# A change to a kernel

A Trainium2 kernel in raw Bass for eight cores. Each change is traced through the code before it is run; then its result is given, and at the end why.

## The inputs

From the reference program:

~~~python
kernel_name = 'mk_adj_preln_d2_adj_r2_28f679'
~~~

The reference program's inputs, by name, type and shape, before any split over the cores:

~~~text
x: float32 [3327, 512]
adj: float32 [3327, 3327]
L0_gnn_weight: float32 [512, 512]
L0_gnn_bias: float32 [512]
L1_gnn_rel_pair_index: int32 [10000, 2]
L1_gnn_Wq: float32 [512, 512]
L1_gnn_bq: float32 [512]
L1_gnn_Wk: float32 [512, 512]
L1_gnn_bk: float32 [512]
~~~

## The kernel

This version passes the check below. Parts that the changes do not touch are left out, as marked.

~~~python
from contextlib import ExitStack
import concourse.bass as bass
import concourse.mybir as mybir
import numpy as np
ALU = mybir.AluOpType
ACT = mybir.ActivationFunctionType
AX = mybir.AxisListType
F32 = mybir.dt.float32
F16 = mybir.dt.float16
BF16 = mybir.dt.bfloat16
I32 = mybir.dt.int32
U32 = mybir.dt.uint32
CORES = 8
P = 128
BANK = 512
N, D = 3327, 512
C = D // P
T = -(-N // P)
NP = T * P
R = -(-N // CORES)
BLOCKS = [(b, min(P, R - b)) for b in range(0, R, P)]
FIRST_ROWS = [min(c * R, N - R) for c in range(CORES)]
HEADS = 8
DK = D // HEADS
PAIRS = 10000
EPS = 1e-5
PARTS = 4
PART_ROWS = P // PARTS
PART_COLS = D // PARTS
assert BLOCKS[-1][1] == PART_ROWS
MASKED = 1e30
SELF_SCORE = 1e-7
GROUP = P
GROUPS = NP // GROUP
H_SCALE = 8.0
ADJ_SCALE = 256.0
G_SCALE = 0.5
W_SCALE = 64.0
def spans(sizes):
    firsts = [sum(sizes[:k]) for k in range(len(sizes))]
    return list(zip(firsts, sizes)), [k for k, n in enumerate(sizes) for _ in range(n)]
LOADS, LOAD_OF = spans([1] * 8 + [2] * 9)
STEPS, STEP_OF = spans([1] * 8 + [2] * 9)
LEAD = 3
COUNTS = {9: (0, 2), 10: (2, 2), 11: (4, 2), 13: (6, 2), 14: (8, 2)}
LATE_COUNTS = [(10, 9), (19, 2), (21, 5)]
CHUNKS = [*COUNTS.values(), *LATE_COUNTS]
RING = 8
H_RING = 4
WARM_UP = 16
W_LOAD = 11
W_STEP = 11
W_OPS = 2
assert (len(STEPS) - W_STEP) * W_OPS == 3 * C
assert all(sum(n for _, n in parts) == T for parts in (LOADS, STEPS, CHUNKS))
def gnn_kernel(nc, dram):
    with ExitStack() as ctx:
        own = {
            "x1": ctx.enter_context(nc.sbuf_tensor("x1_own", [P, len(BLOCKS), D], F32)),
            "h2": ctx.enter_context(nc.sbuf_tensor("h2_own", [P, len(BLOCKS), D], F32)),
            "x1_last": ctx.enter_context(nc.sbuf_tensor("x1_last", [P, PART_COLS], F32)),
            "h2_last": ctx.enter_context(nc.sbuf_tensor("h2_last", [P, PART_COLS], F32)),
            "rstd": ctx.enter_context(nc.sbuf_tensor("rstd_own", [P, len(BLOCKS)], F32)),
            "flag": ctx.enter_context(nc.sbuf_tensor("flag", [1, 1], I32)),
        }
        psum = ctx.enter_context(nc.psum_tensor("psum", [P, 8, BANK], F32))
        own["h2_acc"] = [psum[:, bank, :] for bank in (2, 3, C)]
        stored = [ctx.enter_context(nc.semaphore(f"stored{b}")) for b in range(len(BLOCKS))]
        flag_made = ctx.enter_context(nc.semaphore("flag_made"))
        unpacked = ctx.enter_context(nc.semaphore("unpacked"))
        h2_kept = ctx.enter_context(nc.semaphore("h2_kept"))
        engines = (nc.sync, nc.gpsimd, nc.scalar, nc.vector, nc.tensor)
        finish_rows = own_rows(nc, dram, own, psum, stored, flag_made, ctx)
        for engine in engines:
            engine.br("rows_end")
        with nc.body("general_path"):
            for engine in engines:
                for b in range(len(BLOCKS)):
                    engine.wait_ge(stored[b], 16)
            last = len(BLOCKS) - 1
            for b in range(last):
                nc.vector.tensor_scalar(own["h2"][:, b, :], own["h2_acc"][b], own["rstd"][:, b:b + 1], None, ALU.mult)
            ins = nc.vector.tensor_scalar(own["h2_last"][:], own["h2_last"][:], own["rstd"][:, last:], None, ALU.mult)
            ins.then_inc(h2_kept, 1)
            for engine in engines:
                engine.wait_ge(h2_kept, 1)
            for name in ("x1", "h2"):
                for q in range(PARTS):
                    nc.sync.dma_start(own[name][0:PART_ROWS, len(BLOCKS) - 1, q * PART_COLS:(q + 1) * PART_COLS],
                                      own[name + "_last"][q * PART_ROWS:(q + 1) * PART_ROWS, :]).then_inc(unpacked, 16)
            for engine in engines:
                engine.wait_ge(unpacked, 16 * 2 * PARTS)
            with ExitStack() as full:
                h2_all = full.enter_context(nc.sbuf_tensor("h2_all", [P, T, D], F32))
                kT = full.enter_context(nc.sbuf_tensor("kT", [P, C, NP], F32))
# ... lines 96 to 100 left out
        for engine in engines:
            engine.wait_ge(flag_made, 1)
        ones_found = nc.values_load(own["flag"][0:1, 0:1], min_val=0, max_val=2 * P * T * R,
                                     skip_runtime_bounds_check_because="it is a sum over elements of adj")
        for engine in engines:
            engine.br_cond(ones_found > 0, "general_path", "rows_done")
        nc.switch_bb("rows_done")
        for b in range(len(BLOCKS)):
            nc.sync.wait_ge(stored[b], 16)
def own_rows(nc, dram, own, psum, stored, flag_made, ctx):
    with ExitStack() as buffers:
        def sb(name, shape, dt):
            return buffers.enter_context(nc.sbuf_tensor(name, shape, dt))
        def sem(name):
            return ctx.enter_context(nc.semaphore(name))
# ... lines 116 to 118 left out
        h_hi = sb("h_hi", [P, RING, D], F16)
        h_lo = sb("h_lo", [P, RING, D], F16)
        a_hi = sb("a_hi", [P, RING, R], F16)
        a_lo = sb("a_lo", [P, RING, R], F16)
        g_hi = sb("g_hi", [P, C, R], F16)
        g_lo = sb("g_lo", [P, C, R], F16)
        w_raw = sb("w_raw", [P, C, D], F32)
        w_hi = sb("w_hi", [P, C, D], F16)
        w_lo = sb("w_lo", [P, C, D], F16)
        bias = sb("bias", [P, D], F32)
        rows_out = sb("rows_out", [P, len(BLOCKS) - 1, D], F32)
        x1_last, h2_last = own["x1_last"], own["h2_last"]
        bias_last = sb("bias_last", [P, PART_COLS], F32)
        rows_last = sb("rows_last", [P, PART_COLS], F32)
        spread_last = sb("spread_last", [P, 6], F32)
        own_part = sb("own_part", [P, PARTS, 6], F32)
        spread_parts = sb("spread_parts", [P, PARTS + 1, 6], F32)
        same_row = sb("same_row", [P, P], F32)
        SETS = T + len(BLOCKS)
        bn6 = sb("bn6", [P, SETS, 2, 6], F32)
        mv = sb("mv", [P, SETS, 2], F32)
        turn = sb("turn", [P, T, 2], F32)
        rstd = sb("rstd", [P, T], F32)
        line = sb("line", [P, T, 2], F32)
        minus_mean = sb("minus_mean", [P, len(BLOCKS)], F32)
        rstd_own = own["rstd"]
        minus_half = sb("minus_half", [P, max(n for _, n in STEPS)], F32)
        zeros = sb("zeros", [P, D], F16)
        sign = sb("sign", [P, max(n for _, n in CHUNKS), R], BF16)
        ones_seen = sb("ones_seen", [P, len(CHUNKS)], F32)
        ones_of_row = sb("ones_of_row", [P, 1], F32)
        ones = sb("ones", [P, 1], F32)
        minus_limit = sb("minus_limit", [P, 1], F32)
        g_acc = [psum[:, c, 0:R] for c in range(C)]
        h32 = [psum[:, C + k, :] for k in range(H_RING)]
        flag_acc = psum[0:1, 0, 0:1]
        h2_acc = own["h2_acc"]
        LAST = len(BLOCKS) - 1
        ROW_ORDER = [0, LAST, *range(1, LAST)]
        PLACE = {b: k for k, b in enumerate(ROW_ORDER)}
        HALF_COLS = [slice(0, D // 2), slice(D // 2, D)]
        HALF_ROWS = [slice(0, R // 2), slice(R // 2, R)]
        last_product = psum[:, C + LAST, 0:PART_COLS]
        spread_acc = psum[:, 1, 0:(PARTS + 1) * 6]
        def part(q):
            return slice(q * PART_ROWS, (q + 1) * PART_ROWS), slice(q * PART_COLS, (q + 1) * PART_COLS)
        def product(b):
            return psum[:, C + b, :]
        x_in = [sem(f"x_in{g}") for g in range(len(LOADS))]
        adj_in = [sem(f"adj_in{g}") for g in range(len(LOADS))]
        w_in = sem("w_in")
        bias_in = sem("bias_in")
        last_in = sem("last_in")
        part_zeroed = sem("part_zeroed")
        own_part_made = sem("own_part_made")
        same_row_made = sem("same_row_made")
        parts_spread = sem("parts_spread")
        parts_joined = sem("parts_joined")
        constants = sem("constants")
        zeros_made = sem("zeros_made")
        spread_done = sem("spread_done")
        var_done = sem("var_done")
        eps_zeroed = sem("eps_zeroed")
        eps_laid = sem("eps_laid")
        scale_laid = sem("scale_laid")
        mean_turned = sem("mean_turned")
        rstd_done = sem("rstd_done")
        half_made = sem("half_made")
        stat_done = sem("stat_done")
        first_h_made = sem("first_h_made")
# ... lines 189 to 195 left out
        g_hi_made = sem("g_hi_made")
        g_lo_made = sem("g_lo_made")
        w_scaled = sem("w_scaled")
        w_hi_made = sem("w_hi_made")
# ... lines 200 to 204 left out
        rows_made = [sem(f"rows_made{b}") for b in range(len(BLOCKS))]
        act_counted = sem("act_counted")
# ... lines 207 to 209 left out
        ones_total = sem("ones_total")
        def load_first_x(engine, half):
            cols = HALF_COLS[half]
            engine.dma_start(x[:, 0, cols], dram["x_own"][:, 0, cols]).then_inc(x_in[0], 16)
        def load_first_adj(engine, half):
            cols = HALF_ROWS[half]
            engine.dma_start(adjT[:, 0, cols], dram["adjT_own"][:, 0, cols]).then_inc(adj_in[0], 16)
        def load_x(g):
            first, n = LOADS[g]
            nc.sync.dma_start(x[:, first:first + n, :], dram["x_own"][:, first:first + n, :]).then_inc(x_in[g], 16)
        def load_adj(g):
            first, n = LOADS[g]
            nc.sync.dma_start(adjT[:, first:first + n, :], dram["adjT_own"][:, first:first + n, :]
                              ).then_inc(adj_in[g], 16)
        def sync_loads(sp):
            load_first_x(sp, 0)
            load_first_adj(sp, 0)
            load_x(1)
            for g in range(1, len(LOADS)):
                if g + 1 < len(LOADS):
                    load_x(g + 1)
                load_adj(g)
                if g == W_LOAD:
                    sp.dma_start(w_raw[:], dram["w0"]).then_inc(w_in, 16)
            sp.dma_start(bias[:], dram["b0"].rearrange("(a d) -> a d", a=1).broadcast_to([P, D])
                         ).then_inc(bias_in, 16)
            for q in range(PARTS):
                of, cols = part(q)
                sp.dma_start(x1_last[of, :], dram["x_own"][0:PART_ROWS, LAST, cols]).then_inc(last_in, 16)
                sp.dma_start(bias_last[of, :], dram["b0"].rearrange("(a d) -> a d", a=1)[:, cols].broadcast_to(
                    [PART_ROWS, PART_COLS])).then_inc(last_in, 16)
        def sync_stores(sp):
            first, rows = BLOCKS[-1]
            sp.wait_ge(rows_made[LAST], 1)
            sp.dma_start(dram["out"][first:first + rows, :].rearrange("r (q j) -> q r j", q=PARTS), rows_last[:]
                         ).then_inc(stored[LAST], 16)
            for b, (first, rows) in enumerate(BLOCKS[:-1]):
                sp.wait_ge(rows_made[b], 1)
                sp.dma_start(dram["out"][first:first + rows, :], rows_out[0:rows, b, :]).then_inc(stored[b], 16)
        def scales(pool, s):
            t, n = STEPS[s]
            of = slice(t, t + n)
            pool.wait_ge(var_done, s + 1)
            nc.gpsimd.tensor_scalar(turn[:, of, 1], mv[:, of, 0], -H_SCALE, 1.0, ALU.mult, ALU.mult
                                    ).then_inc(mean_turned, 1)
            nc.gpsimd.tensor_tensor(rstd[:, of], mv[:, of, 1], minus_half[:, 0:n], ALU.pow).then_inc(rstd_done, 1)
            pool.wait_ge(mean_turned, s + 1)
            pool.wait_ge(rstd_done, s + 1)
            nc.gpsimd.tensor_tensor(line[:, of, :], turn[:, of, :],
                                    rstd[:, of].rearrange("p (n a) -> p n a", a=1).broadcast_to([P, n, 2]), ALU.mult
                                    ).then_inc(stat_done, 1)
        def row_scales(pool, b):
            pool.wait_ge(var_done, len(STEPS) + PLACE[b] + 1)
            if b < LAST:
                nc.gpsimd.tensor_scalar(minus_mean[:, b:b + 1], mv[:, T + b, 0:1], -1.0, 1.0, ALU.mult, ALU.mult
                                        ).then_inc(mean_turned, 1)
            nc.gpsimd.tensor_tensor(rstd_own[:, b:b + 1], mv[:, T + b, 1:2], minus_half[:, 0:1], ALU.pow
                                    ).then_inc(rstd_done, 1)
        def pool_tiles(pool):
            def split_weight(k, part):
                if part == 0:
                    pool.wait_ge(w_in, 16)
                    nc.gpsimd.tensor_scalar(w_raw[:, k, :], w_raw[:, k, :], W_SCALE, 1.0, ALU.mult, ALU.mult
                                            ).then_inc(w_scaled, 1)
                elif part == 1:
                    pool.wait_ge(w_scaled, k + 1)
                    nc.gpsimd.tensor_scalar(w_hi[:, k, :], w_raw[:, k, :], 1.0, 1.0, ALU.mult, ALU.mult
# ... lines 277 to 281 left out
            nc.gpsimd.memset(minus_half[:], -0.5).then_inc(half_made, 1)
            nc.gpsimd.memset(same_row[:], 0.0).then_inc(same_row_made, 1)
            for k, d in enumerate(range(1 - PARTS, PARTS)):
                pool.wait_ge(same_row_made, k + 1)
# ... lines 286 to 297 left out
            for b in range(LAST):
                nc.gpsimd.tensor_tensor(x1[:, b, :], x[:, b, :], bias[:], ALU.add).then_inc(bias_added, 1)
            pool.wait_ge(last_in, 16 * 2 * PARTS)
            nc.gpsimd.tensor_tensor(x1_last[:], x1_last[:], bias_last[:], ALU.add).then_inc(bias_added, 1)
        def pool_rows(pool):
            for b in ROW_ORDER:
                row_scales(pool, b)
        act_counts = [0]
        def count_ones(act, chunk):
            first, n = chunk
            if act_counts[0] > 0:
                act.wait_ge(act_counted, act_counts[0])
            k = CHUNKS.index(chunk)
            nc.scalar.activation(sign[:, 0:n, :], adjT[:, first:first + n, :], ACT.Sign, bias=minus_limit[:],
                                 accum_out=ones_seen[:, k:k + 1]).then_inc(act_counted, 1)
            act_counts[0] += 1
        def act_tiles(act):
            def make_h(t):
                act.wait_ge(stat_done, STEP_OF[t] + 1)
                if t >= H_RING:
                    act.wait_ge(h_lo_made, STEP_OF[t - H_RING] + 1)
                nc.scalar.activation(h32[t % H_RING], x[:, t, :], ACT.Relu, bias=line[:, t, 1:2],
                                     scale=line[:, t, 0:1]).then_inc(h_made, 1)
            def ring_free(t, n):
                if t >= RING:
                    act.wait_ge(tile_used, STEP_OF[t + n - 1 - RING] + 1)
            def h_high(s):
                t, n = STEPS[s]
                ring_free(t, n)
                act.wait_ge(h_made, t + n - 1)
                bank, slot = C + t % H_RING, t % RING
                nc.scalar.activation(h_hi[:, slot:slot + n, :], psum[:, bank:bank + n, :], ACT.Copy
                                     ).then_inc(h_hi_made, 1)
            def adj_high(s):
                t, n = STEPS[s]
                ring_free(t, n)
                for g in range(LOAD_OF[t], LOAD_OF[t + n - 1] + 1):
                    act.wait_ge(adj_in[g], 16 if g > 0 else 16 * len(HALF_ROWS))
                slot = t % RING
                nc.scalar.activation(a_hi[:, slot:slot + n, :], adjT[:, t:t + n, :], ACT.Copy,
                                     scale=ADJ_SCALE).then_inc(a_hi_made, 1)
            load_first_x(act, 1)
            load_first_adj(act, 1)
            act.wait_ge(constants, 1)
            nc.scalar.activation(sign[:, 0, 0:1], ones[:], ACT.Copy)
            adj_high(0)
            act.wait_ge(stat_done, 1)
            nc.scalar.activation(h_hi[:, 0, :], x[:, 0, :], ACT.Relu, bias=line[:, 0, 1:2],
                                 scale=line[:, 0, 0:1]).then_inc(h_hi_made, 1)
            for s, (t, n) in enumerate(STEPS):
                if s > 0:
                    adj_high(s)
                    for k in range(t, t + n):
                        make_h(k)
                    h_high(s)
                if s in COUNTS:
                    count_ones(act, COUNTS[s])
            count_ones(act, LATE_COUNTS[0])
            for c in range(C):
                act.wait_ge(g_done, c + 1)
                nc.scalar.activation(g_hi[:, c, :], g_acc[c], ACT.Copy,
                                     scale=G_SCALE / (ADJ_SCALE * H_SCALE)).then_inc(g_hi_made, 1)
        def act_rows(act):
            act.wait_ge(act_counted, len(CHUNKS) - 2)
            nc.scalar.activation(sign[:, 0, 0:1], ones[:], ACT.Copy).then_inc(act_warm, 1)
            act.wait_ge(act_warm, 1)
            for b in range(LAST):
                if b + 1 < LAST:
                    count_ones(act, LATE_COUNTS[b + 1])
                act.wait_ge(mean_turned, len(STEPS) + b + 1)
                nc.scalar.activation(h2_acc[b], x1[:, b, :], ACT.Relu, bias=minus_mean[:, b:b + 1]).then_inc(h2_made, 1)
        def dve_tiles(dve):
            def x_spread(t):
                dve.wait_ge(x_in[LOAD_OF[t]], 16 if t > 0 else 16 * len(HALF_COLS))
                nc.vector.bn_stats(bn6[:, t, 0, :], x[:, t, :]).then_inc(spread_done, 1)
            def x_variances(s):
                first, n = STEPS[s]
                dve.wait_ge(spread_done, first + n)
                for k in range(first, first + n):
                    ins = nc.vector.bn_aggr(mv[:, k, :], bn6[:, k].rearrange("p a n -> p (a n)"))
                ins.then_inc(var_done, 1)
            def adj_low(s):
                t, n = STEPS[s]
                slot = t % RING
                dve.wait_ge(a_hi_made, s + 1)
                nc.vector.scalar_tensor_tensor(out=a_lo[:, slot:slot + n, :], in0=adjT[:, t:t + n, :],
                                               scalar=ADJ_SCALE, in1=a_hi[:, slot:slot + n, :], op0=ALU.mult,
                                               op1=ALU.subtract).then_inc(a_lo_made, 1)
            def first_h():
                dve.wait_ge(stat_done, 1)
                nc.vector.tensor_scalar(h32[0], x[:, 0, :], mv[:, 0, 0:1], line[:, 0, 0:1], ALU.subtract, ALU.mult
                                        ).then_inc(first_h_made, 1)
            def first_h_low():
                dve.wait_ge(h_hi_made, 1)
                dve.wait_ge(first_h_made, 1)
                nc.vector.scalar_tensor_tensor(out=h_lo[:, 0, :], in0=h32[0], scalar=0.0, in1=h_hi[:, 0, :],
                                               op0=ALU.max, op1=ALU.subtract).then_inc(h_lo_made, 1)
            def h_low(s):
                t, n = STEPS[s]
                bank, slot = C + t % H_RING, t % RING
                dve.wait_ge(h_hi_made, s + 1)
                dve.wait_ge(h_made, t + n - 1)
                nc.vector.tensor_tensor(h_lo[:, slot:slot + n, :], psum[:, bank:bank + n, :],
                                        h_hi[:, slot:slot + n, :], ALU.subtract).then_inc(h_lo_made, 1)
            nc.vector.memset(zeros[:], 0.0).then_inc(zeros_made, 1)
            nc.vector.memset(ones[:], 1.0)
            nc.vector.memset(minus_limit[:], 2.0 ** -24 - 1.0).then_inc(constants, 1)
            nc.vector.memset(bn6[:, :, 1, :], 0.0).then_inc(eps_zeroed, 1)
            nc.vector.memset(spread_parts[:, PARTS, :], 0.0).then_inc(eps_zeroed, 1)
            nc.vector.memset(own_part[:], 0.0).then_inc(part_zeroed, 1)
            dve.wait_ge(eps_zeroed, 2)
            nc.vector.memset(bn6[:, :, 1, 2], EPS * D)
            nc.vector.memset(spread_parts[:, PARTS, 2:3], EPS * D / PARTS).then_inc(eps_laid, 1)
            dve.wait_ge(part_zeroed, 1)
            for q in range(PARTS):
                ins = nc.vector.memset(own_part[part(q)[0], q, :], 1.0)
            ins.then_inc(own_part_made, 1)
            x_spread(0)
            dve.wait_ge(eps_laid, 1)
            x_variances(0)
            adj_low(0)
            x_spread(1)
            x_variances(1)
            first_h()
            x_spread(2)
            first_h_low()
            x_variances(2)
            spread_steps = 3
            for s in range(1, len(STEPS)):
                last = sum(STEPS[s]) - 1
                ahead = [q for q in range(spread_steps, len(STEPS)) if STEPS[q][0] <= last + LEAD]
                spread_steps += len(ahead)
# ... lines 430 to 438 left out
        def dve_rows(dve):
            links = [0]
            def linked(ins):
                links[0] += 1
                ins.then_inc(link, 1)
                dve.wait_ge(link, links[0])
            def add_product(b):
                linked(nc.vector.scalar_tensor_tensor(out=x1[:, b, :], in0=product(b), scalar=1.0 / (G_SCALE * W_SCALE),
                                                      in1=x1[:, b, :], op0=ALU.mult, op1=ALU.add))
            def row_variances(b):
                dve.wait_ge(product_done, b + 1)
                add_product(b)
                linked(nc.vector.bn_stats(bn6[:, T + b, 0, :], x1[:, b, :]))
                nc.vector.bn_aggr(mv[:, T + b, :], bn6[:, T + b].rearrange("p a n -> p (a n)")).then_inc(var_done, 1)
            def add_rows(b):
                dve.wait_ge(h2_made, b + 1)
                dve.wait_ge(rstd_done, len(STEPS) + PLACE[b] + 1)
                nc.vector.scalar_tensor_tensor(out=rows_out[:, b, :], in0=h2_acc[b], scalar=rstd_own[:, b:b + 1],
                                               in1=x1[:, b, :], op0=ALU.mult, op1=ALU.add).then_inc(rows_made[b], 1)
            for c in range(C):
                dve.wait_ge(g_hi_made, c + 1)
                nc.vector.scalar_tensor_tensor(out=g_lo[:, c, :], in0=g_acc[c], scalar=G_SCALE / (ADJ_SCALE * H_SCALE),
                                               in1=g_hi[:, c, :], op0=ALU.mult,
                                               op1=ALU.subtract).then_inc(g_lo_made, 1)
            dve.wait_ge(bias_added, len(BLOCKS))
            dve.wait_ge(last_done, 1)
            linked(nc.vector.scalar_tensor_tensor(out=x1_last[:], in0=last_product, scalar=1.0 / (G_SCALE * W_SCALE),
                                                  in1=x1_last[:], op0=ALU.mult, op1=ALU.add))
            linked(nc.vector.bn_stats(spread_last[:], x1_last[:]))
            dve.wait_ge(own_part_made, 1)
            nc.vector.tensor_tensor(spread_parts[:, 0:PARTS, :],
                                    spread_last[:].rearrange("p (a n) -> p a n", a=1).broadcast_to([P, PARTS, 6]),
                                    own_part[:], ALU.mult).then_inc(parts_spread, 1)
            row_variances(0)
            dve.wait_ge(parts_joined, 1)
            nc.vector.bn_aggr(mv[:, T + LAST, :], spread_acc).then_inc(var_done, 1)
            dve.wait_ge(var_done, len(STEPS) + PLACE[LAST] + 1)
            linked(nc.vector.tensor_scalar(h2_last[:], x1_last[:], mv[:, T + LAST, 0:1], 0.0, ALU.subtract, ALU.max))
            row_variances(1)
            dve.wait_ge(rstd_done, len(STEPS) + PLACE[LAST] + 1)
            nc.vector.scalar_tensor_tensor(out=rows_last[:], in0=h2_last[:], scalar=rstd_own[:, LAST:], in1=x1_last[:],
                                           op0=ALU.mult, op1=ALU.add).then_inc(rows_made[LAST], 1)
            row_variances(2)
            dve.wait_ge(act_counted, len(CHUNKS))
            nc.vector.tensor_reduce(ones_of_row[:], ones_seen[:], AX.X, ALU.add).then_inc(ones_summed, 1)
            for b in range(LAST):
                add_rows(b)
            dve.wait_ge(ones_total, 1)
            nc.vector.tensor_scalar(flag[0:1, 0:1], flag_acc, float(P * T * R), None, ALU.add).then_inc(flag_made, 1)
        def pe_products(pe):
            def times_high(t, c):
                hi = h_hi[:, t % RING, c * P:(c + 1) * P]
                nc.tensor.matmul(g_acc[c], hi, a_hi[:, t % RING, :], start=(t == 0), stop=False)
                nc.tensor.matmul(g_acc[c], hi, a_lo[:, t % RING, :], start=False, stop=False)
            def times_low(t, c):
                return nc.tensor.matmul(g_acc[c], h_lo[:, t % RING, c * P:(c + 1) * P], a_hi[:, t % RING, :],
                                        start=False, stop=(t == T - 1))
            pe.wait_ge(zeros_made, 1)
            for _ in range(WARM_UP):
                nc.tensor.matmul(psum[:, 0, :], zeros[:, 0:P], zeros[:], start=True, stop=True)
            for s, (t, n) in enumerate(STEPS):
                pe.wait_ge(h_hi_made, s + 1)
                pe.wait_ge(a_lo_made, s + 1)
# ... lines 502 to 512 left out
                        for k in range(t, t + n):
                            mm = times_low(k, c)
                        mm.then_inc(g_done, 1)
            pe.wait_ge(w_lo_made, C)
            def high_times_weight(b):
                first, rows = BLOCKS[b]
                for k in range(C):
                    if b == 0:
                        pe.wait_ge(g_hi_made, k + 1)
                    hi = g_hi[:, k, first:first + rows]
                    nc.tensor.matmul(product(b), hi, w_hi[:, k, :], start=(k == 0), stop=False)
                    nc.tensor.matmul(product(b), hi, w_lo[:, k, :], start=False, stop=False)
            def low_times_weight(b):
                first, rows = BLOCKS[b]
                for k in range(C):
                    mm = nc.tensor.matmul(product(b), g_lo[:, k, first:first + rows], w_hi[:, k, :], start=False,
                                          stop=(k == C - 1))
                mm.then_inc(product_done, 1)
            high_times_weight(0)
            first, rows = BLOCKS[LAST]
            for k in range(C):
                pe.wait_ge(g_lo_made, k + 1)
                for g, w in ((g_hi, w_hi), (g_hi, w_lo), (g_lo, w_hi)):
                    for q in range(PARTS):
                        of, cols = part(q)
                        mm = nc.tensor.matmul(last_product[of, :], g[:, k, first:first + rows], w[:, k, cols],
                                              start=(k == 0 and w is w_hi and g is g_hi),
                                              stop=(k == C - 1 and g is g_lo))
            mm.then_inc(last_done, 1)
            low_times_weight(0)
            high_times_weight(1)
            pe.wait_ge(same_row_made, 2 * PARTS)
            pe.wait_ge(parts_spread, 1)
            nc.tensor.matmul(spread_acc, same_row[:], spread_parts[:].rearrange("p q n -> p (q n)"), start=True, stop=True
                             ).then_inc(parts_joined, 1)
            low_times_weight(1)
            high_times_weight(2)
            low_times_weight(2)
            pe.wait_ge(constants, 1)
            pe.wait_ge(ones_summed, 1)
            nc.tensor.matmul(flag_acc, ones_of_row[:], ones[:], start=True, stop=True).then_inc(ones_total, 1)
        sync_loads(nc.sync)
        pool_tiles(nc.gpsimd)
        act_tiles(nc.scalar)
        dve_tiles(nc.vector)
        pe_products(nc.tensor)
        def finish_rows():
            sync_stores(nc.sync)
            pool_rows(nc.gpsimd)
            act_rows(nc.scalar)
            dve_rows(nc.vector)
        return finish_rows
def all_keys(nc, dram, psum, h2_all, kT):
    HALF = T // 2
    assert T % 2 == 0
    with ExitStack() as ctx:
        def sb(name, shape, dt):
            return ctx.enter_context(nc.sbuf_tensor(name, shape, dt))
        def sem(name):
            return ctx.enter_context(nc.semaphore(name))
# ... lines 573 to 580 left out
        row = sb("all_row", [P, D], F32)
        h2T = sb("all_h2T", [P, C, P], F32)
        bn6 = sb("all_bn6", [P, 6], F32)
        mv = sb("all_mv", [P, 2], F32)
# ... lines 585 to 599 left out
        var_done = sem("all_var_done")
# ... lines 601 to 615 left out
        def _(sp):
# ... lines 617 to 619 left out
            sp.dma_start(bk[:], dram["bk"]).then_inc(inputs_in, 16)
            sp.dma_start(bias[:], dram["b0"].rearrange("(a d) -> a d", a=1).broadcast_to([P, D])).then_inc(inputs_in, 16)
            for j in range(GROUPS):
                for half in range(2):
# ... lines 624 to 631 left out
        def _(pool):
# ... lines 633 to 637 left out
            steps = [0]
            def step(ins):
                steps[0] += 1
                ins.then_inc(pool_step, 1)
                pool.wait_ge(pool_step, steps[0])
            pool.wait_ge(ident_made, 1)
            for s in range(2 * T):
                pool.wait_ge(var_done, s + 1)
                nc.gpsimd.tensor_scalar(minus_mean[:], mv[:, 0:1], -1.0, 1.0, ALU.mult, ALU.mult)
                step(nc.gpsimd.tensor_scalar(var_eps[:], mv[:, 1:2], EPS, 1.0, ALU.add, ALU.mult))
# ... lines 648 to 654 left out
        @block.scalar
        def _(act):
            for t in range(T):
                act.wait_ge(stat_done, t + 1)
                nc.scalar.activation(h[:, t, :], h[:, t, :], ACT.Relu, bias=nmr[:], scale=rstd[:]).then_inc(h_made, 1)
            for j in range(GROUPS):
                act.wait_ge(half_used, 2 * (j + 1))
                if j > 0:
                    act.wait_ge(row_done, j * GROUP // P)
                for c in range(C):
                    ins = nc.scalar.activation(gT[:, c, :], g_acc[c], ACT.Copy)
                ins.then_inc(g_kept, 1)
                for t in range(j * GROUP // P, (j + 1) * GROUP // P):
                    act.wait_ge(stat_done, T + t + 1)
                    nc.scalar.activation(h2_all[:, t, :], row[:], ACT.Relu, bias=nmr[:], scale=rstd[:]).then_inc(h2_made, 1)
                    act.wait_ge(h2_turned, t + 1)
                    if t > 0:
                        act.wait_ge(k_done, t)
                    nc.scalar.activation(h2T[:].rearrange("p c n -> p (c n)"), turned, ACT.Copy).then_inc(h2T_kept, 1)
        @block.vector
        def _(dve):
            def spreads(values, s):
                nc.vector.bn_stats(bn6[:], values).then_inc(spread, 1)
                dve.wait_ge(spread, s + 1)
                if s > 0:
                    dve.wait_ge(stat_done, s)
                nc.vector.bn_aggr(mv[:], bn6[:]).then_inc(var_done, 1)
                dve.wait_ge(var_done, s + 1)
            dve.wait_ge(x_in, 16)
            for t in range(T):
                spreads(h[:, t, :], t)
            dve.wait_ge(inputs_in, 16 * 4)
            for t in range(T):
# ... lines 688 to 695 left out
                for c in range(C):
                    ins = nc.vector.tensor_scalar(kT[:, c, t * P:(t + 1) * P], k_acc[:, c * P:(c + 1) * P],
                                                  bk[:, c:c + 1], None, ALU.add)
                ins.then_inc(k_kept, 1)
        @block.tensor
        def _(pe):
# ... lines 702 to 738 left out
def attention(nc, dram, own, psum, h2_all, kT, stored):
    ENTRY_ROWS = max(r for r in range(1, P + 1) if PAIRS % r == 0)
    ENTRY_COLS = PAIRS // ENTRY_ROWS
    COLS = [(c, min(BANK, NP - c)) for c in range(0, NP, BANK)]
    BATCHES = [(j, min(BANK // P, T - j)) for j in range(0, T, BANK // P)]
    assert R * N + PAIRS < 1 << 24
    with ExitStack() as ctx:
        def sb(name, shape, dt):
            return ctx.enter_context(nc.sbuf_tensor(name, shape, dt))
        def sem(name):
            return ctx.enter_context(nc.semaphore(name))
# ... lines 750 to 769 left out
        listed_dram = nc.dram_tensor("listed_pairs", [R * N + PAIRS, 1], F32).ap()
        listed_rows = listed_dram[0:R * N, :].rearrange("(r c) a -> r (c a)", c=N)
        turned, q_acc, out_acc = psum[:, 0, :], psum[:, 1, :], psum[:, 4, :]
        def dots(head, k):
            return psum[:, 2 + (head * len(COLS) + k) % 2, :]
# ... lines 775 to 801 left out
        def _(sp):
# ... lines 803 to 811 left out
            for b, (first, rows) in enumerate(BLOCKS):
# ... lines 813 to 816 left out
                sp.wait_ge(result_made, b + 1)
                sp.wait_ge(stored[b], 16)
                sp.dma_start(dram["out"][first:first + rows, :], result[0:rows, :]).then_inc(result_stored, 16)
            sp.wait_ge(result_stored, 16 * len(BLOCKS))
        @block.gpsimd
        def _(pool):
            nc.gpsimd.iota(column[:], pattern=[[1, NP]], base=0, channel_multiplier=0,
                           allow_small_or_imprecise_dtypes=True)
            nc.gpsimd.iota(spare[:], pattern=[[1, ENTRY_COLS]], base=R * N, channel_multiplier=ENTRY_COLS,
                           allow_small_or_imprecise_dtypes=True).then_inc(iota_made, 1)
            nc.gpsimd.memset(found[:], 1.0)
            nc.gpsimd.memset(ident[:], 0.0).then_inc(ident_step, 1)
# ... lines 829 to 840 left out
        @block.scalar
        def _(act):
            for b, (first, rows) in enumerate(BLOCKS):
                for head in range(HEADS):
                    act.wait_ge(top_made, b * HEADS + head + 1)
                    nc.scalar.activation(score[0:rows, :], score[0:rows, :], ACT.Exp, bias=minus_top[0:rows], scale=1.0,
                                         accum_out=total[0:rows]).then_inc(exp_done, 1)
        @block.vector
        def _(dve):
            links = [0]
            def linked(ins):
                links[0] += 1
                ins.then_inc(link, 1)
                dve.wait_ge(link, links[0])
            last = BLOCKS[-1][1]
# ... lines 856 to 875 left out
            for b, (first, rows) in enumerate(BLOCKS):
# ... lines 877 to 885 left out
                for c in range(C):
                    ins = nc.vector.tensor_scalar(qT[:, c, of], q_acc[:, c * P:c * P + rows], bq[:, c:c + 1], None, ALU.add)
                ins.then_inc(q_kept, 1)
                dve.wait_ge(masks_in, 32 * (b + 1))
                bias_b, scale_b, score_b, mean_b = (wide[of, :] for wide in (bias_of, scale_of, score, factor))
# ... lines 891 to 899 left out
                for head in range(HEADS):
# ... lines 901 to 907 left out
                    linked(nc.vector.tensor_reduce(top[of], score_b, AX.X, ALU.max))
                    nc.vector.tensor_scalar(minus_top[of], top[of], -1.0, None, ALU.mult).then_inc(top_made, 1)
                    dve.wait_ge(exp_done, heads_before + 1)
                    linked(nc.vector.reciprocal(share[of], total[of]))
# ... lines 912 to 916 left out
                    else:
                        ins = nc.vector.scalar_tensor_tensor(out=mean_b, in0=score_b, scalar=share[of], in1=mean_b,
                                                             op0=ALU.mult, op1=ALU.add)
                    ins.then_inc(factor_made, 1)
                    dve.wait_ge(factor_made, heads_before + 1)
                for g, (j, n) in enumerate(BATCHES):
# ... lines 923 to 927 left out
                if b > 0:
                    dve.wait_ge(result_stored, 16 * b)
                nc.vector.tensor_tensor(result[of, :], out_acc[of, :], x1[of, b, :], ALU.add).then_inc(result_made, 1)
        @block.tensor
        def _(pe):
# ... lines 933 to 935 left out
            for b, (first, rows) in enumerate(BLOCKS):
# ... lines 937 to 951 left out
                for head in range(HEADS):
                    c, lanes = head * DK // P, slice(head * DK % P, head * DK % P + DK)
                    for k, (col, n) in enumerate(COLS):
# ... lines 955 to 957 left out
                        nc.tensor.matmul(dots(head, k)[0:rows, 0:n], qT[lanes, c, 0:rows], kT[lanes, c, col:col + n],
                                         start=True, stop=True).then_inc(dots_done, 1)
                pe.wait_ge(factor_made, (b + 1) * HEADS)
                for g, (j, n) in enumerate(BATCHES):
# ... lines 962 to 974 left out
def build_program():
    nc = bass.Bass("TRN2", target_bir_lowering=False)
    shapes = {
        "x_own": ([P, T, D], F32), "adjT_own": ([P, T, R], F32), "w0": ([P, C, D], F32), "b0": ([D], F32),
        "x_all": ([P, T, D], F32), "adjT_all": ([GROUPS, P, T, GROUP], F32), "adj_own": ([R, N], F32),
        "own_nodes": ([P, len(BLOCKS) + 1], I32), "pairs": ([PAIRS, 2], I32), "wqT": ([P, C, D], F32),
        "bq": ([P, C], F32), "wkT": ([P, C, D], F32), "bk": ([P, C], F32),
    }
    dram = {n: nc.dram_tensor(n, s, dt, kind="ExternalInput").ap() for n, (s, dt) in shapes.items()}
    dram["out"] = nc.dram_tensor("out", [R, D], F32, kind="ExternalOutput").ap()
    gnn_kernel(nc, dram)
    return nc
def by_partition(a):
    return np.ascontiguousarray(a.reshape(-1, P, a.shape[1]).transpose(1, 0, 2))
# ... lines 989 to 1004 left out
    for first in FIRST_ROWS:
# ... lines 1006 to 1015 left out
~~~

## The check

Each version is built for the chip and then run in the instruction-level simulator with its race detector on. The run must end, and the outputs must be finite and agree with the reference within bounds. A version can fail by a data race, a semaphore race, a deadlock, NaN or inf, wrong values, a read of memory that it has not written, or a refusal by the build. The simulator fills memory that was never written with NaN and refuses most reads of bytes that still belong to an earlier tile. The race detector takes semaphore waits and drains, with what follows from them, as order. Queue order serves between TensorE's matmuls and transposes, except in the row-tile case below; on another engine it does not order a compute instruction's write after an earlier compute instruction's read, whatever the distance. It also counts as data races, when nothing orders them, two engines on one PSUM bank and 32-partition quadrant, reads included; two matmuls from different row tiles of one tiling mode into one bank and quadrant; and two Pool instructions in which different Q7 cores both read or both write the same 16 partitions, the cores being counted from each operand's start partition. A wait on an engine's compute instruction covers its earlier compute instructions. Most reads of SBUF or PSUM bytes last written under another tensor's name are refused, padding included.

## Change 1, to the kernel above

~~~diff
--- before.py
+++ after.py
@@ -43,7 +43,7 @@
 STEPS, STEP_OF = spans([1] * 8 + [2] * 9)
 LEAD = 3
 COUNTS = {9: (0, 2), 10: (2, 2), 11: (4, 2), 13: (6, 2), 14: (8, 2)}
-LATE_COUNTS = [(10, 9), (19, 2), (21, 5)]
+LATE_COUNTS = [(10, 9), (19, 7)]
 CHUNKS = [*COUNTS.values(), *LATE_COUNTS]
 RING = 8
 H_RING = 4
@@ -131,8 +131,7 @@
         bias_last = sb("bias_last", [P, PART_COLS], F32)
         rows_last = sb("rows_last", [P, PART_COLS], F32)
         spread_last = sb("spread_last", [P, 6], F32)
-        own_part = sb("own_part", [P, PARTS, 6], F32)
-        spread_parts = sb("spread_parts", [P, PARTS + 1, 6], F32)
+        eps_part = sb("eps_part", [P, 6], F32)
         same_row = sb("same_row", [P, P], F32)
         SETS = T + len(BLOCKS)
         bn6 = sb("bn6", [P, SETS, 2, 6], F32)
@@ -159,7 +158,7 @@
         HALF_COLS = [slice(0, D // 2), slice(D // 2, D)]
         HALF_ROWS = [slice(0, R // 2), slice(R // 2, R)]
         last_product = psum[:, C + LAST, 0:PART_COLS]
-        spread_acc = psum[:, 1, 0:(PARTS + 1) * 6]
+        spread_acc = psum[:, 1, 0:(PARTS + 1) * 6].rearrange("p (q n) -> p q n", n=6)
         def part(q):
             return slice(q * PART_ROWS, (q + 1) * PART_ROWS), slice(q * PART_COLS, (q + 1) * PART_COLS)
         def product(b):
@@ -169,8 +168,6 @@
         w_in = sem("w_in")
         bias_in = sem("bias_in")
         last_in = sem("last_in")
-        part_zeroed = sem("part_zeroed")
-        own_part_made = sem("own_part_made")
         same_row_made = sem("same_row_made")
         parts_spread = sem("parts_spread")
         parts_joined = sem("parts_joined")
@@ -238,14 +235,17 @@
                 sp.dma_start(x1_last[of, :], dram["x_own"][0:PART_ROWS, LAST, cols]).then_inc(last_in, 16)
                 sp.dma_start(bias_last[of, :], dram["b0"].rearrange("(a d) -> a d", a=1)[:, cols].broadcast_to(
                     [PART_ROWS, PART_COLS])).then_inc(last_in, 16)
+        def store_block(engine, b):
+            first, rows = BLOCKS[b]
+            engine.wait_ge(rows_made[b], 1)
+            engine.dma_start(dram["out"][first:first + rows, :], rows_out[0:rows, b, :]).then_inc(stored[b], 16)
         def sync_stores(sp):
             first, rows = BLOCKS[-1]
             sp.wait_ge(rows_made[LAST], 1)
             sp.dma_start(dram["out"][first:first + rows, :].rearrange("r (q j) -> q r j", q=PARTS), rows_last[:]
                          ).then_inc(stored[LAST], 16)
-            for b, (first, rows) in enumerate(BLOCKS[:-1]):
-                sp.wait_ge(rows_made[b], 1)
-                sp.dma_start(dram["out"][first:first + rows, :], rows_out[0:rows, b, :]).then_inc(stored[b], 16)
+            for b in range(LAST - 1):
+                store_block(sp, b)
         def scales(pool, s):
             t, n = STEPS[s]
             of = slice(t, t + n)
@@ -358,14 +358,15 @@
                 nc.scalar.activation(g_hi[:, c, :], g_acc[c], ACT.Copy,
                                      scale=G_SCALE / (ADJ_SCALE * H_SCALE)).then_inc(g_hi_made, 1)
         def act_rows(act):
-            act.wait_ge(act_counted, len(CHUNKS) - 2)
+            act.wait_ge(act_counted, len(CHUNKS) - 1)
             nc.scalar.activation(sign[:, 0, 0:1], ones[:], ACT.Copy).then_inc(act_warm, 1)
             act.wait_ge(act_warm, 1)
             for b in range(LAST):
-                if b + 1 < LAST:
-                    count_ones(act, LATE_COUNTS[b + 1])
                 act.wait_ge(mean_turned, len(STEPS) + b + 1)
                 nc.scalar.activation(h2_acc[b], x1[:, b, :], ACT.Relu, bias=minus_mean[:, b:b + 1]).then_inc(h2_made, 1)
+                if b == 0:
+                    count_ones(act, LATE_COUNTS[1])
+            store_block(act, LAST - 1)
         def dve_tiles(dve):
             def x_spread(t):
                 dve.wait_ge(x_in[LOAD_OF[t]], 16 if t > 0 else 16 * len(HALF_COLS))
@@ -403,15 +404,10 @@
             nc.vector.memset(ones[:], 1.0)
             nc.vector.memset(minus_limit[:], 2.0 ** -24 - 1.0).then_inc(constants, 1)
             nc.vector.memset(bn6[:, :, 1, :], 0.0).then_inc(eps_zeroed, 1)
-            nc.vector.memset(spread_parts[:, PARTS, :], 0.0).then_inc(eps_zeroed, 1)
-            nc.vector.memset(own_part[:], 0.0).then_inc(part_zeroed, 1)
+            nc.vector.memset(eps_part[:], 0.0).then_inc(eps_zeroed, 1)
             dve.wait_ge(eps_zeroed, 2)
             nc.vector.memset(bn6[:, :, 1, 2], EPS * D)
-            nc.vector.memset(spread_parts[:, PARTS, 2:3], EPS * D / PARTS).then_inc(eps_laid, 1)
-            dve.wait_ge(part_zeroed, 1)
-            for q in range(PARTS):
-                ins = nc.vector.memset(own_part[part(q)[0], q, :], 1.0)
-            ins.then_inc(own_part_made, 1)
+            nc.vector.memset(eps_part[:, 2:3], EPS * D / PARTS).then_inc(eps_laid, 1)
             x_spread(0)
             dve.wait_ge(eps_laid, 1)
             x_variances(0)
@@ -461,17 +457,13 @@
                                                in1=g_hi[:, c, :], op0=ALU.mult,
                                                op1=ALU.subtract).then_inc(g_lo_made, 1)
             dve.wait_ge(bias_added, len(BLOCKS))
+            row_variances(0)
             dve.wait_ge(last_done, 1)
             linked(nc.vector.scalar_tensor_tensor(out=x1_last[:], in0=last_product, scalar=1.0 / (G_SCALE * W_SCALE),
                                                   in1=x1_last[:], op0=ALU.mult, op1=ALU.add))
-            linked(nc.vector.bn_stats(spread_last[:], x1_last[:]))
-            dve.wait_ge(own_part_made, 1)
-            nc.vector.tensor_tensor(spread_parts[:, 0:PARTS, :],
-                                    spread_last[:].rearrange("p (a n) -> p a n", a=1).broadcast_to([P, PARTS, 6]),
-                                    own_part[:], ALU.mult).then_inc(parts_spread, 1)
-            row_variances(0)
+            nc.vector.bn_stats(spread_last[:], x1_last[:]).then_inc(parts_spread, 1)
             dve.wait_ge(parts_joined, 1)
-            nc.vector.bn_aggr(mv[:, T + LAST, :], spread_acc).then_inc(var_done, 1)
+            nc.vector.bn_aggr(mv[:, T + LAST, :], spread_acc.rearrange("p q n -> p (q n)")).then_inc(var_done, 1)
             dve.wait_ge(var_done, len(STEPS) + PLACE[LAST] + 1)
             linked(nc.vector.tensor_scalar(h2_last[:], x1_last[:], mv[:, T + LAST, 0:1], 0.0, ALU.subtract, ALU.max))
             row_variances(1)
@@ -525,13 +517,15 @@
             def low_times_weight(b):
                 first, rows = BLOCKS[b]
                 for k in range(C):
+                    if b == 0:
+                        pe.wait_ge(g_lo_made, k + 1)
                     mm = nc.tensor.matmul(product(b), g_lo[:, k, first:first + rows], w_hi[:, k, :], start=False,
                                           stop=(k == C - 1))
                 mm.then_inc(product_done, 1)
             high_times_weight(0)
+            low_times_weight(0)
             first, rows = BLOCKS[LAST]
             for k in range(C):
-                pe.wait_ge(g_lo_made, k + 1)
                 for g, w in ((g_hi, w_hi), (g_hi, w_lo), (g_lo, w_hi)):
                     for q in range(PARTS):
                         of, cols = part(q)
@@ -539,11 +533,14 @@
                                               start=(k == 0 and w is w_hi and g is g_hi),
                                               stop=(k == C - 1 and g is g_lo))
             mm.then_inc(last_done, 1)
-            low_times_weight(0)
             high_times_weight(1)
             pe.wait_ge(same_row_made, 2 * PARTS)
             pe.wait_ge(parts_spread, 1)
-            nc.tensor.matmul(spread_acc, same_row[:], spread_parts[:].rearrange("p q n -> p (q n)"), start=True, stop=True
+            pe.wait_ge(eps_laid, 1)
+            for q in range(PARTS):
+                of = part(q)[0]
+                nc.tensor.matmul(spread_acc[:, q, :], same_row[of, :], spread_last[of, :], start=True, stop=True)
+            nc.tensor.matmul(spread_acc[:, PARTS, :], same_row[:], eps_part[:], start=True, stop=True
                              ).then_inc(parts_joined, 1)
             low_times_weight(1)
             high_times_weight(2)
~~~

### Trace

1. The hunks in order.
- `LATE_COUNTS` becomes `[(10, 9), (19, 7)]`, so `CHUNKS` has 7 entries and `ones_seen` 7 columns.
- `own_part` and `spread_parts` are removed. `eps_part` [P, 6] F32 is new.
- `spread_acc` (bank 1, 30 columns) gets a `(q n)` view.
- Semaphores `part_zeroed` and `own_part_made` are removed.
- `store_block` is new. SP stores the last block and blocks 0 and 1.
- `act_rows` waits for `len(CHUNKS) - 1`, counts once after b == 0, and issues the block 2 store.
- The DVE constants write `eps_part`.
- `dve_rows` puts `row_variances(0)` first. `bn_stats` into `spread_last` increments `parts_spread`, and `bn_aggr` reads a flattened view.
- `low_times_weight(0)` moves up and waits on `g_lo_made`. The last block's loop loses that wait.
- One spread matmul becomes four matmuls on slices of 32 partitions plus one of 128, with an added `eps_laid` wait.

2. Counts. T = ceil(3327/128) = 26 and R = 416, so `BLOCKS` starts at 0, 128, 256, 384 with rows 128, 128, 128, 32, and LAST = 3. The chunks sum to 10 + 9 + 7 = 26, which meets the assert. The `sign` buffer holds max n = 9 tiles, so 7 fit. `ones_seen` columns 0..6 each get written: five in `COUNTS`, then k = 5 and k = 6.

3. Does the ACT counting still order correctly? At entry to `act_rows`, `act_counts[0]` is 6 and the wait is for 7 - 1 = 6. The warm copy writes `sign[:, 0, 0:1]`, followed by `act.wait_ge(act_warm, 1)`. `count_ones` then waits 6 and raises `act_counted` to 7. DVE's `wait_ge(act_counted, len(CHUNKS))` needs 7, which comes after h2 block 0 only. That block needs `mean_turned` 17 + 1, and Pool produces it from `var_done` 18, given by `row_variances(0)`. No cycle arises.

4. Removed semaphores. The only waits on `part_zeroed` and `own_part_made` were in the deleted DVE lines. `eps_zeroed` still gets two increments (`bn6` and `eps_part`) before `wait_ge(eps_zeroed, 2)`. `eps_laid` is raised once, on the memset of `eps_part[:, 2:3]`, and that increment covers the earlier DVE memsets. PE's `wait_ge(eps_laid, 1)` covers all of `eps_part`.

5. The DVE and PE order by hand.
- PE: `high_times_weight(0)`, then `low_times_weight(0)` with `g_lo_made` 1..4, so `product_done` = 1. The last block's `g_lo` reads follow those waits on the same queue. Then `last_done` = 1 and `high_times_weight(1)`, then the wait on `parts_spread`.
- DVE: the four `g_lo` writes, `bias_added` 4, `row_variances(0)` with `product_done` 1, `last_done`, the linked `x1_last` write, and `bn_stats` raising `parts_spread`; then it waits on `parts_joined`.
- PE is released and raises `parts_joined`. DVE then makes `var_done` 17 + 2, which Pool's `PLACE[LAST]` = 1 expects. Block 1 takes `product_done` 2 after `low_times_weight(1)`. No deadlock.

6. Stores. `store_block(act, 2)` waits for `rows_made[2]`, which DVE raises in `add_rows(2)` after `h2_made` 3. ACT has already issued that h2 activation. `rows_out` block 2 goes to `out` rows 256..383, disjoint from the SP stores. `stored[2]` gets one DMA, and both the final SP wait and the general path wait for 16. This closes.

7. PSUM across engines. Products sit in banks 4, 5, 6, `last_product` in 7, `h2_acc` in 2, 3, 4, and spread in 1. Could PE's spread write meet ACT's or DVE's earlier read of `g_acc[1]`? PE has waited on all four `g_hi_made` and `g_lo_made`, so those reads are finished. `h2_acc[2]` in bank 4 follows `mean_turned` 20, thus `row_variances(2)`, which is after every product(0) use. Clean.

8. Values of the new matmuls. The removed product masked `spread_last` with `own_part` before summing over all 128 partitions with `same_row`. Limiting the contraction to partitions `of` picks the same quarter, provided `same_row` has ones where p and m agree modulo 32. Its filling lines are partly left out, but the range over `1 - PARTS..PARTS - 1` and the old use fit that pattern. The eps term sums four copies of EPS * D / 4, as before. Each `start=True` clears only bits in bank 1, not data, and nothing accumulates across groups, so columns written earlier survive. Arithmetic is sound.

9. Row tiles. The new lines are `nc.tensor.matmul(spread_acc[:, q, :], same_row[of, :], spread_last[of, :], start=True, stop=True)` with `of` = 0:32, 32:64, 64:96, 96:128. Contraction is K = 32 and M = 128. The Trainium skill's page "TensorE: Matmul & The Clock Gate" takes the row tile position from where `lhsT` and `rhs` start in SBUF, so q = 0, 1, 2, 3 run on row tiles 0, 32, 64, 96.
All four outputs are `psum[:, 1, ...]`: partitions 0..127 of bank 1, at columns 0..5, 6..11, 12..17, 18..23. The columns are disjoint, but bank and all four quadrants are shared. Does anything order q = 0 against q = 1? No increment is attached and no wait lies in the loop; the three waits stand in front of it. Only queue order is left. The skill's page "PSUM — Partial Sum Buffer" says that two writes from different row tiles of one tiling mode into one bank × quadrant collide, and the stated check counts exactly that as a data race. Disjoint columns do not help, as the collision goes by bank and quadrant.

10. Is that pattern already present elsewhere? The last block's matmuls use `last_product[of, :]` with full K = 128: different column tiles, one row tile and distinct quadrants. That is a different case and gives no cover. The fifth spread matmul uses K = 128, another tiling mode, and does not mend the pairs among the first four.

11. Weighing. Semaphore values, counts, stores and arithmetic close. The four spread matmuls lie on the ordinary path of every run and are adjacent with no wait between, so the race detector should meet them on every schedule, before the outputs are compared. The forecast is a data race on PSUM bank 1 between matmuls on row tiles 0 and 32 and their successors.

Verdict before the run: it fails with a data race (chance of passing: 4 in 100).

### Result

The version failed with a data race.

~~~text
PsumBankConflict: PSUM bank conflict (core 0): PE WRITE(psum) and the earlier PE WRITE(psum) both use PSUM bank 1, partitions 0-31, and nothing orders them: the earlier instruction is PE instruction #397 and engine PE is only synchronized with PE instructions through #388. PSUM collision: two Tensor Engine matmuls from different row tiles (stationary operands at SBUF partitions 0 and 32, tiling mode 32x128) write the same PSUM bank quadrant (partitions 0-127 and 0-127) without ordering. The PE array runs different row tiles of one tiling mode concurrently; on trn2 this is NRT error 1004 (PSUM_COLLISION) at 4 or more fp32 columns per matmul and silently wrong sums at 1-2 columns.
Prior Instruction I-1084 :  PE Matmult out=[dt.float32@psum_set+512:[[4096, 128], [1, 6]]] in=[dt.float32@spread_last_set:[[6, 32], [1, 6]], dt.float32@same_row_set:[[128, 32], [1, 128]]] start_tensor_calc=True stop_tensor_calc=True tile_size=(32, 128) tile_position=(0, 0) 
Current Instruction I-1085 :  PE Matmult out=[dt.float32@psum_set+518:[[4096, 128], [1, 6]]] in=[dt.float32@spread_last_set+192:[[6, 32], [1, 6]], dt.float32@same_row_set+4096:[[128, 32], [1, 128]]] start_tensor_calc=True stop_tensor_calc=True tile_size=(32, 128) tile_position=(32, 0) 
~~~

## Trying a fix

Step 9 found this fault: I-1084 is the spread matmul for q = 0 and I-1085 that for q = 1, at `psum` columns 512 and 518, both in bank 1. A repair must make each matmul wait for its predecessor's completion. Counting on `parts_joined` keeps the slices and the contiguous `spread_acc`.

~~~diff
--- before.py
+++ after.py
@@ -463,5 +463,5 @@
                                                   in1=x1_last[:], op0=ALU.mult, op1=ALU.add))
             nc.vector.bn_stats(spread_last[:], x1_last[:]).then_inc(parts_spread, 1)
-            dve.wait_ge(parts_joined, 1)
+            dve.wait_ge(parts_joined, PARTS + 1)
             nc.vector.bn_aggr(mv[:, T + LAST, :], spread_acc.rearrange("p q n -> p (q n)")).then_inc(var_done, 1)
             dve.wait_ge(var_done, len(STEPS) + PLACE[LAST] + 1)
@@ -540,5 +540,7 @@
             for q in range(PARTS):
                 of = part(q)[0]
-                nc.tensor.matmul(spread_acc[:, q, :], same_row[of, :], spread_last[of, :], start=True, stop=True)
+                nc.tensor.matmul(spread_acc[:, q, :], same_row[of, :], spread_last[of, :], start=True, stop=True
+                                 ).then_inc(parts_joined, 1)
+                pe.wait_ge(parts_joined, q + 1)
             nc.tensor.matmul(spread_acc[:, PARTS, :], same_row[:], eps_part[:], start=True, stop=True
                              ).then_inc(parts_joined, 1)
~~~

Each sliced matmul completes before PE issues the next, so no two row tiles meet in bank 1. The semaphore reaches 4 in the loop and 5 with the eps matmul; DVE waits for all 5. Every increment that a PE wait leaves uncounted comes after that wait in PE order, so neither a semaphore race nor a deadlock should arise. What remains is a second fault hidden behind the first, in the reordered rows or the ACT store, where the recount finds none. Chance of passing: 90 in 100.

The patched version passed the check.

The pass confirms the cause and the count of 5 on `parts_joined`; the patched version was not run on a chip. The patch cures the fault, since each 32-row matmul now completes before the next is issued. Waiting is not the only possible repair, though the text before the run says that a repair must do so: four outputs in four different PSUM banks would not meet either, but `spread_acc` would then no longer be contiguous; no run tried it. It gives up their overlap. The wait after q = 3 also holds back the `eps_part` matmul, which is of another tiling mode; no run tested whether that one is needed. The rest of the change stays.

## Why change 1 failed

The rule is the one in step 9, from the PSUM skill page and the stated check: matmuls from different row tiles of one tiling mode need more than queue order in one bank and quadrant. Before the change, a single matmul on `same_row[:]` over all 128 partitions left no such pair.

A chip would be harmed: the skill page measured error 1004 at four or more fp32 columns per matmul, and there are six here (this kernel itself not run on one).

The trace in hindsight. The forecast was right and reached the real cause. Step 9 decided it, by deriving the row tiles from the operands' start partitions, placing all outputs in one bank, and finding no wait in the loop. Step 10 rightly set apart the `last_product[of, :]` matmuls, which have full K and separate quadrants.

Recounted: 7 chunks summing to 26, `act_counted` 6 then 7, `mean_turned` 18 and 20, `var_done` 19, `product_done` 1 and 2.

Step 8 rested on left-out filling lines of `same_row`. The patched version keeps the sliced contraction, and its outputs agree with the reference, which supports that step. It also keeps the moved stores, counts and `row_variances(0)`, so it supports steps 3, 5 and 6 in the simulator.

To carry over. Where matmuls contract over slices of the partitions, as when one full-height matmul is split, take each one's row tile from its operands' start partition. Then check that no two from different row tiles of one tiling mode write the same PSUM bank and quadrant with only queue order between them, even at disjoint columns.
